# A change to a kernel

A Trainium2 kernel in Tile for eight cores. Each change is traced through the code before it is run; then its result is given, and at the end why.

## The inputs

From the reference program:

~~~python
kernel_name = 'mk_conv_seq_d2_conv_nchw64_9b43a4'
~~~

The reference program's inputs, by name, type and shape, before any split over the cores:

~~~text
x: bfloat16 [8, 64, 64, 64]
L0_conv_g_w: bfloat16 [32, 64]
L0_conv_g_b: bfloat16 [32]
L0_conv_theta_w: bfloat16 [32, 64]
L0_conv_theta_b: bfloat16 [32]
L0_conv_phi_w: bfloat16 [32, 64]
L0_conv_phi_b: bfloat16 [32]
L0_conv_W_w: bfloat16 [64, 32]
L0_conv_W_b: bfloat16 [64]
L0_conv_Wz1_w: bfloat16 [64, 32]
L0_conv_Wz1_b: bfloat16 [64]
L0_conv_mb: bfloat16 [32, 256]
L1_conv_weight: bfloat16 [64, 64]
~~~

## The kernel

This version passes the check below.

~~~python
import concourse.bass as bass
import concourse.tile as tile
from concourse import mybir
from concourse.masks import make_identity
BF = mybir.dt.bfloat16
F32 = mybir.dt.float32
AF = mybir.ActivationFunctionType
OP = mybir.AluOpType
C = 64
N = 4096
CI = 32
NT = 8
NJ = 32
G = 2
K2 = 85.0
DL = -95.0
def input_shard_spec():
    return {"x": (("core_a", "core_b", "hbm"), None, None, None)}
def kernel(tc, ins, outs):
    nc = tc.nc
    out = outs[0]
    groups = [list(range(8))]
    scale = float(CI) ** -0.5
    with (
        tc.sbuf_pool(name="const", bufs=1) as cp,
        tc.sbuf_pool(name="work", bufs=2) as wp,
        tc.sbuf_pool(name="epool", bufs=10) as ep,
        tc.psum_pool(name="ps", bufs=2) as ps,
        tc.psum_pool(name="pacc", bufs=1) as pacc,
        tc.psum_pool(name="pc", bufs=1) as pcp,
        tc.psum_pool(name="ptp", bufs=1) as ptp,
        tc.psum_pool(name="pm", bufs=1) as pm,
    ):
        xin = ins["x"].rearrange("b c h w -> (b c) (h w)")
        col = lambda n: ins[n].rearrange("(c o) -> c o", o=1)
        ttb = cp.tile([32, 65], BF, name="ttb")
        ppb = cp.tile([32, 65], BF, name="ppb")
        xq = cp.tile([128, N], BF, name="xq")
        nc.scalar.dma_start(out=ttb[:, 0:64], in_=ins["L0_conv_theta_w"][:, :])
        nc.sync.dma_start(out=ppb[:, 0:64], in_=ins["L0_conv_phi_w"][:, :])
        nc.scalar.dma_start(out=ttb[:, 64:65], in_=col("L0_conv_theta_b"))
        nc.sync.dma_start(out=xq[0:64, 0:512], in_=xin[:, 0:512])
        nc.scalar.dma_start(out=xq[0:64, 512:1024], in_=xin[:, 512:1024])
        nc.sync.dma_start(out=xq[0:64, 1024:2560], in_=xin[:, 1024:2560])
        mbc = cp.tile([32, 256], BF, name="mbc")
        nc.scalar.dma_start(out=ppb[:, 64:65], in_=col("L0_conv_phi_b"))
        nc.scalar.dma_start(out=mbc[:], in_=ins["L0_conv_mb"][:, :])
        nc.sync.dma_start(out=xq[0:64, 2560:4096], in_=xin[:, 2560:4096])
        wg = cp.tile([96, 64], BF, name="wg")
        gw = cp.tile([64, 32], BF, name="gw")
        vmb = cp.tile([128, 2, 33], BF, name="vmb")
        wwst = cp.tile([64, 64], BF, name="wwst")
        w1 = cp.tile([64, 64], BF, name="w1")
        bst = cp.tile([128, 8], BF, name="bst")
        nc.gpsimd.dma_start(out=wg[0:32, :], in_=ins["L0_conv_g_w"][:, :])
        nc.gpsimd.dma_start(out=wwst[:, 0:32], in_=ins["L0_conv_W_w"][:, :])
        nc.gpsimd.dma_start(out=wwst[:, 32:64], in_=ins["L0_conv_Wz1_w"][:, :])
        nc.sync.dma_start(out=w1[:], in_=ins["L1_conv_weight"][:, :])
        for r in range(2):
            nc.sync.dma_start(out=bst[r * 64:(r + 1) * 64, 2:3], in_=col("L0_conv_W_b"))
            nc.sync.dma_start(out=bst[r * 64:(r + 1) * 64, 3:4], in_=col("L0_conv_Wz1_b"))
        nc.sync.dma_start(out=bst[0:32, 4:5], in_=col("L0_conv_g_b"))
        warm = cp.tile([128, 1], F32, name="warm")
        nc.vector.memset(warm[:], 0.0)
        nc.scalar.activation(warm[:], warm[:], AF.Exp)
        nc.vector.memset(xq[64:128, 0:512], 1.0)
        nc.vector.memset(xq[64:128, 512:N], 1.0)
        lu = cp.tile([64, 128], BF, name="lu")
        kb = cp.tile([128, 256], BF, name="kb")
        U = cp.tile([128, N], BF, name="U")
        lb = cp.tile([32, 128], BF, name="lb")
        pw = pm.tile([128, 512], F32, name="pmt2", tag="pm")
        nc.tensor.matmul(pw[0:64, 0:65], ppb[:, 0:64], ttb[:], start=True, stop=True)
        nc.vector.tensor_copy(lu[:, 0:64], pw[0:64, 0:64])
        nc.vector.tensor_scalar(lu[:, 64:128], pw[0:64, 64:65].to_broadcast([64, 64]), 1.0 / 64, None, OP.mult)
        def u_step(t, p, eng):
            nc.tensor.matmul(p, lu[:], xq[0:64, t * 512:(t + 1) * 512], start=True, stop=True)
        def u_evac(t, p, eng):
            sl = slice(t * 512, (t + 1) * 512)
            if eng == "v":
                nc.vector.tensor_copy(U[:, sl], p)
            else:
                nc.scalar.copy(U[:, sl], p)
        ident = cp.tile([128, 128], BF, name="ident")
        make_identity(nc, ident[:])
        for k in range(0, 8, G):
            pt = ps.tile([128, G * 512], F32, name="st", tag="s")
            for b, t in enumerate(range(k, min(8, k + G))):
                u_step(t, pt[:, b * 512:(b + 1) * 512], None)
            for b, t in enumerate(range(k, min(8, k + G))):
                u_evac(t, pt[:, b * 512:(b + 1) * 512], "v" if t % 2 == 0 else "s")
        nc.vector.tensor_copy(lb[:, 0:64], ppb[:, 0:64])
        nc.vector.tensor_scalar(lb[:, 64:128], ppb[:, 64:65].to_broadcast([32, 64]), 1.0 / 64, None, OP.mult)
        pk = pm.tile([128, 512], F32, name="pmt2", tag="pm")
        nc.tensor.matmul(pk[:, 0:256], lb[:], mbc[:], start=True, stop=True)
        nc.vector.tensor_scalar(kb[:], pk[:, 0:256], scale, None, OP.mult)
        vg = cp.tile([128, NJ, 33], BF, name="vg")
        nc.gpsimd.memset(vg[:, :, 32:33], 1.0)
        nc.gpsimd.memset(vmb[:, :, 32:33], 1.0)
        mbT = pm.tile([128, 512], BF, name="pmt", tag="pm")
        nc.tensor.transpose(mbT[:, 0:32], mbc[:, 0:128], ident[0:32, 0:32])
        nc.tensor.transpose(mbT[:, 32:64], mbc[:, 128:256], ident[0:32, 0:32])
        nc.tensor.transpose(mbT[0:64, 64:128], wwst[:], ident[0:64, 0:64])
        nc.tensor.transpose(mbT[0:64, 128:160], wg[0:32, :], ident[0:32, 0:32])
        ww = cp.tile([64, 128], BF, name="ww")
        nc.vector.tensor_copy(gw[:], mbT[0:64, 128:160])
        nc.vector.tensor_copy(vmb[:, :, 0:32], mbT[:, 0:64].rearrange("p (k c) -> p k c", c=32))
        nc.vector.tensor_copy(ww[:, 0:64], mbT[0:64, 64:128])
        nc.vector.tensor_copy(ww[:, 64:128], mbT[0:64, 64:128])
        for h in range(2):
            pg = pm.tile([128, 512], F32, name="pmt2", tag="pm")
            for j in range(16):
                jj = h * 16 + j
                nc.tensor.matmul(pg[:, j * 32:(j + 1) * 32], xq[0:64, jj * 128:(jj + 1) * 128], gw[:], start=True, stop=True)
            nc.vector.tensor_copy(vg[:, h * 16:(h + 1) * 16, 0:32], pg[:].rearrange("p (j c) -> p j c", c=32))
        pb = pm.tile([128, 512], F32, name="pmt2", tag="pm")
        bf = cp.tile([128, 8], F32, name="bf")
        nc.tensor.matmul(pb[:, 0:1], ww[0:32, :], bst[0:32, 4:5], start=True, stop=True)
        nc.vector.tensor_add(bf[:, 2:3], bst[:, 2:3], bst[:, 3:4])
        nc.vector.tensor_add(bf[:, 3:4], bf[:, 2:3], pb[:, 0:1])
        zbias = bf[:, 3:4]
        ident2 = cp.tile([64, 128], BF, name="ident2")
        nc.gpsimd.tensor_copy(ident2[:, 0:64], ident[0:64, 0:64])
        nc.gpsimd.tensor_copy(ident2[:, 64:128], ident[0:64, 0:64])
        negone = cp.tile([64, 64], BF, name="negone")
        nc.gpsimd.memset(negone[:], -1.0 / 64)
        zd = cp.tile([128, N], BF, name="zd")
        zk = cp.tile([128, N], BF, name="zk")
        zq = cp.tile([128, N], BF, name="zq")
        nc.gpsimd.memset(zk[64:96, :], 1.0)
        nc.gpsimd.memset(zq[96:128, :], 1.0)
        sel = cp.tile([128, 1], BF, name="sel")
        nc.gpsimd.memset(sel[:], 0.0)
        nc.gpsimd.memset(sel[64:96, :], 1.0)
        wcol = cp.tile([128, NJ], F32, name="wcol")
        cacc = cp.tile([128, NT, 260], F32, name="cacc")
        vc = cp.tile([128, NJ, 65], BF, name="vc")
        nc.gpsimd.memset(vc[:, :, 64:65], 1.0)
        every = cp.tile([128, NT, 8, 256], BF, name="every")
        mine = cp.tile([128, NT, 256], BF, name="mine")
        bcol = cp.tile([128, 4], F32, name="bcol")
        nc.vector.memset(bcol[:, 0:1], K2)
        nc.vector.memset(bcol[:, 1:2], DL)
        nc.vector.memset(bcol[:, 2:3], 0.5 * (DL - K2))
        state = {}
        def scoresA(t, tiles):
            st = ps.tile([128, G * 512], F32, name="st", tag="s")
            qs = slice(t * 512, (t + 1) * 512)
            for b, (kind, j) in enumerate(tiles):
                o = st[:, b * 512:(b + 1) * 512]
                lhs = kb if kind == "b" else U
                nc.tensor.matmul(o, lhs[:, j * 128:(j + 1) * 128], xq[:, qs], start=True, stop=True)
            return st
        def scoresC(t, js, sym):
            st = ps.tile([128, G * 512], F32, name="st", tag="s")
            kk = 128 if sym else 96
            for b, j in enumerate(js):
                nc.tensor.matmul(st[:, b * 512:(b + 1) * 512], zk[0:kk, j * 128:(j + 1) * 128],
                                 zq[0:kk, t * 512:(t + 1) * 512], start=True, stop=True)
            return st
        def expo(st, n, bias=0.0):
            e = ep.tile([128, G * 512], BF, name="e", tag="e")
            nc.scalar.activation(e[:, 0:n * 512], st[:, 0:n * 512], AF.Exp, bias=bias)
            return e
        def pvA(t, e, tiles, last):
            first = t not in state
            if first:
                state[t] = pacc.tile([128, 512], F32, name="acc", tag="acc")
            acc = state[t]
            for b, (kind, j) in enumerate(tiles):
                for it in range(4):
                    off = it * 66 + (33 if kind == "b" else 0)
                    nc.tensor.matmul(acc[:, off:off + 33], e[:, b * 512 + it * 128: b * 512 + (it + 1) * 128],
                                     vmb[:, j, :] if kind == "b" else vg[:, j, :],
                                     start=first, stop=last and b == len(tiles) - 1, skip_group_check=True)
                    first = False
        def pvC(acc, e, js, first, last):
            for b, j in enumerate(js):
                for it in range(4):
                    nc.tensor.matmul(acc[:, it * 65:(it + 1) * 65], e[:, b * 512 + it * 128: b * 512 + (it + 1) * 128],
                                     vc[:, j, :], start=first, stop=last and b == len(js) - 1, skip_group_check=True)
                    first = False
        def epiA(t):
            acc = state[t]
            av = acc[:, 0:264].rearrange("p (i k c) -> p (i k) c", i=4, c=33)
            yy = wp.tile([128, 4, 64], BF, name="yy")
            YY = wp.tile([64, 512], BF, name="YY")
            zsq = wp.tile([64, 512], BF, name="zsq")
            qs = slice(t * 512, (t + 1) * 512)
            def s0():
                rl = wp.tile([128, 8, 1], F32, name="rl")
                nc.vector.reciprocal(rl[:], av[:, :, 32:33])
                nc.vector.tensor_tensor(yy[:].rearrange("p i (k c) -> p (i k) c", c=32), av[:, :, 0:32],
                                        rl[:].to_broadcast([128, 8, 32]), OP.mult)
            def s1():
                p = pm.tile([128, 512], BF, name="pmt", tag="pm")
                for it in range(4):
                    nc.tensor.transpose(p[0:64, it * 128:(it + 1) * 128], yy[:, it, :], ident[:])
                nc.vector.tensor_copy(YY[:], p[0:64, :])
            def s2():
                p = pm.tile([128, 512], F32, name="pmt2", tag="pm")
                nc.tensor.matmul(p[:], ww[:], YY[:], start=True, stop=False)
                nc.tensor.matmul(p[:], ident2[:], xq[0:64, qs], start=False, stop=True)
                nc.vector.tensor_scalar(zd[:, qs], p[:], zbias, None, OP.add)
                nc.gpsimd.tensor_copy(zk[0:64, qs], zd[0:64, qs])
                nc.gpsimd.tensor_copy(zq[0:64, qs], zd[0:64, qs])
                nc.vector.tensor_mul(zsq[:], zd[0:64, qs], zd[0:64, qs])
            def s3():
                p = pm.tile([128, 512], F32, name="pmt2", tag="pm")
                nc.tensor.matmul(p[64:128, :], negone[:], zsq[:], start=True, stop=True)
                nc.vector.tensor_copy(zq[64:96, qs], p[64:96, :])
                nc.vector.tensor_copy(zk[96:128, qs], p[96:128, :])
            def s4():
                p = pm.tile([128, 512], F32, name="pmt2", tag="pm")
                for it in range(4):
                    j = t * 4 + it
                    nc.tensor.matmul(p[:, it * 64:(it + 1) * 64], zd[0:64, j * 128:(j + 1) * 128], w1[:], start=True, stop=True)
                    nc.tensor.matmul(p[:, 256 + it:257 + it], zq[:, j * 128:(j + 1) * 128], sel[:], start=True, stop=True)
                nc.vector.tensor_copy(vc[:, t * 4:(t + 1) * 4, 0:64], p[:, 0:256].rearrange("p (j c) -> p j c", c=64))
                nc.scalar.activation(wcol[:, t * 4:(t + 1) * 4], p[:, 256:260], AF.Exp, bias=bcol[:, 2:3], scale=-0.5)
            return [s0, s1, s2, s3, s4]
        def epiC(t, acc, fresh):
            yo = wp.tile([128, 2, 2, 64], BF, name="yo")
            def s0():
                src = acc
                if not fresh:
                    src = wp.tile([128, 260], F32, name="csum")
                    nc.vector.tensor_tensor(src[:], acc[:, 0:260], cacc[:, t, :], OP.add)
                av = src[:, 0:260].rearrange("p (i c) -> p i c", c=65)
                rl = wp.tile([128, 4, 1], F32, name="rlc")
                nc.vector.reciprocal(rl[:], av[:, :, 64:65])
                for a in range(2):
                    nc.vector.tensor_tensor(yo[:, :, a, :], av[:, 2 * a:2 * a + 2, 0:64],
                                            rl[:, 2 * a:2 * a + 2].to_broadcast([128, 2, 64]), OP.mult)
            def s1():
                p = pm.tile([128, 512], BF, name="pmt", tag="pm")
                for h in range(2):
                    nc.tensor.transpose(p[:, h * 128:(h + 1) * 128], yo[:, h].rearrange("p a c -> p (a c)"), ident[:])
                for a in range(2):
                    pr = slice(a * 64, (a + 1) * 64)
                    nc.vector.tensor_tensor(mine[pr, t, :], p[pr, 0:256], zd[pr, t * 512 + a * 256: t * 512 + (a + 1) * 256], OP.add)
            def s2():
                with tc.collective(replica_groups=groups, shared_outs=[every[:, t]], sems=1) as cc:
                    (recv,) = cc.sems
                    inc = cc.remote_dma_broadcast_einops(every[:, t], mine[:, t], remote_sem=recv, repeat="R p f -> S p R f")
                    cc.wait_inc(recv, inc, acquire=[every[:, t]])
                ov = out.rearrange("r c h w -> c r (h w)")
                for a in range(2):
                    (nc.sync if a == 0 else nc.gpsimd).dma_start(
                        out=ov[:, :, t * 512 + a * 256: t * 512 + (a + 1) * 256], in_=every[a * 64:(a + 1) * 64, t])
            return [s0, s1, s2]
        LAG = 2
        agenda = {}
        def at(n, f):
            agenda.setdefault(n, []).append(f)
        def emit_A(n, t, g):
            tl = [("b", 0), ("b", 1)] + [("a", j) for j in range(NJ)]
            tiles = tl[g * G:(g + 1) * G]
            last = g == 16
            e = expo(scoresA(t, tiles), len(tiles))
            at(n + LAG, lambda: pvA(t, e, tiles, last))
            if last:
                for k, f in enumerate(epiA(t)):
                    at(n + LAG + k, f)
        csess = {}
        pairs = {}
        def emit_C(n, kind, t, u, half, first, last):
            js = [u * 4 + half * 2, u * 4 + half * 2 + 1]
            sym = kind == "sym"
            e = expo(scoresC(t, js, sym), 2, bias=bcol[:, 0:1] if sym else bcol[:, 1:2])
            d = e
            if sym:
                d = ep.tile([128, G * 512], BF, name="es", tag="es", bufs=4)
                for b, j in enumerate(js):
                    nc.vector.tensor_scalar(d[:, b * 512:(b + 1) * 512], e[:, b * 512:(b + 1) * 512],
                                            wcol[:, j:j + 1], wcol[:, j:j + 1], OP.mult, OP.mult)
            key = (kind == "rev", t, u if kind == "rev" else None)
            def direct():
                if first:
                    csess[key] = pcp.tile([128, 512], F32, name="accC", tag="accC")
                pvC(csess[key], d, js, first, last)
                if last:
                    if kind != "rev" and t < NT - 1:
                        nc.vector.tensor_copy(cacc[:, t, :], csess[key][:, 0:260])
            at(n + LAG + (1 if sym else 0), direct)
            if last and (kind == "rev" or t == NT - 1):
                def fin():
                    for k, f in enumerate(epiC(t, csess[key], kind != "rev")):
                        at(cur[0] + k, f) if k else f()
                at(n + LAG, fin)
            if sym:
                pairs.setdefault((t, u), []).append(e)
                if half == 1:
                    es = pairs[(t, u)]
                    et = ep.tile([128, 4, 512], BF, name="et", tag="et", bufs=3)
                    def trans(h):
                        pt = ptp.tile([128, 2, 512], BF, name="pT", tag="pT")
                        for i in range(2):
                            it = h * 2 + i
                            for jj in range(4):
                                nc.tensor.transpose(pt[:, i, jj * 128:(jj + 1) * 128],
                                                    es[jj // 2][:, (jj % 2) * 512 + it * 128:(jj % 2) * 512 + (it + 1) * 128], ident[:])
                        for i in range(2):
                            w = wcol[:, t * 4 + h * 2 + i: t * 4 + h * 2 + i + 1]
                            nc.vector.tensor_scalar(et[:, h * 2 + i, :], pt[:, i, :], w, w, OP.mult, OP.mult)
                    def pvt():
                        p = pm.tile([128, 512], F32, name="pmt2", tag="pm")
                        first = True
                        for it in range(4):
                            for jj in range(4):
                                nc.tensor.matmul(p[:, jj * 65:(jj + 1) * 65], et[:, it, jj * 128:(jj + 1) * 128],
                                                 vc[:, t * 4 + it, :], start=first, stop=it == 3, skip_group_check=True)
                                first = False
                        nc.vector.tensor_tensor(cacc[:, u, :], p[:, 0:260], cacc[:, u, :], OP.add)
                    at(n + LAG, lambda: trans(0))
                    at(n + LAG + 1, lambda: trans(1))
                    at(n + LAG + 3, pvt)
        def c_groups(t):
            res = []
            sess = [("non", t, t)] + [("sym" if t < NT - 1 else "non", t, u) for u in range(t)]
            for k, (kind, tt, u) in enumerate(sess):
                for half in range(2):
                    res.append((kind, tt, u, half, k == 0 and half == 0, k == len(sess) - 1 and half == 1))
            if t == NT - 1:
                for u in range(t):
                    for half in range(2):
                        res.append(("rev", u, t, half, half == 0, half == 1))
            return res
        slots = []
        for t in range(NT):
            for g in range(17):
                slots.append((t * 17 + g, 0, ("A", t, g)))
            cg = c_groups(t)
            for k, c in enumerate(cg):
                slots.append(((t + 1) * 17 + 6 + k * 17.0 / len(cg) if t < NT - 1 else (t + 1) * 17 + 6 + k * 0.01, 1 + k, ("C",) + c))
        slots.sort(key=lambda q: (q[0], q[1]))
        cur = [0]
        n = 0
        while n < len(slots) or agenda:
            cur[0] = n
            if n < len(slots):
                item = slots[n][2]
                if item[0] == "A":
                    emit_A(n, item[1], item[2])
                else:
                    kind, t, u, half, first, last = item[1:]
                    if kind == "rev":
                        emit_C(n, kind, t, u, half, first, last)
                    else:
                        emit_C(n, kind, t, u, half, first, last)
            fs = agenda.get(n, [])
            k = 0
            while k < len(fs):
                fs[k]()
                k += 1
            agenda.pop(n, None)
            n += 1
~~~

## The check

Each version is built for the chip and then run in the instruction-level simulator with its race detector on. The run must end, and the outputs must be finite and agree with the reference within bounds. A version can fail by a data race, a semaphore race, a deadlock, NaN or inf, wrong values, a read of memory that it has not written, or a refusal by the build. The simulator fills memory that was never written with NaN and refuses most reads of bytes that still belong to an earlier tile. Tile gives a tile its slot at its first write; tiles of one tag take their slots in the order in which the code first writes them, while other ready work may be reordered; a deadlock over slots is found when the kernel is built. The race detector takes semaphore waits and drains, with what follows from them, as order. Queue order serves between TensorE's matmuls and transposes, except in the row-tile case below; on another engine it does not order a compute instruction's write after an earlier compute instruction's read, whatever the distance. It also counts as data races, when nothing orders them, two engines on one PSUM bank and 32-partition quadrant, reads included; two matmuls from different row tiles of one tiling mode into one bank and quadrant; and two Pool instructions in which different Q7 cores both read or both write the same 16 partitions, the cores being counted from each operand's start partition. A wait on an engine's compute instruction covers its earlier compute instructions. Most reads of SBUF or PSUM bytes last written under another tensor's name are refused, padding included.

## Change 1, to the kernel above

~~~diff
--- before.py
+++ after.py
@@ -28,8 +28,7 @@
         tc.psum_pool(name="ps", bufs=2) as ps,
         tc.psum_pool(name="pacc", bufs=1) as pacc,
         tc.psum_pool(name="pc", bufs=1) as pcp,
-        tc.psum_pool(name="ptp", bufs=1) as ptp,
-        tc.psum_pool(name="pm", bufs=1) as pm,
+        tc.psum_pool(name="pm", bufs=2) as pm,
     ):
         xin = ins["x"].rearrange("b c h w -> (b c) (h w)")
         col = lambda n: ins[n].rearrange("(c o) -> c o", o=1)
@@ -240,81 +239,102 @@
                     pr = slice(a * 64, (a + 1) * 64)
                     nc.vector.tensor_tensor(mine[pr, t, :], p[pr, 0:256], zd[pr, t * 512 + a * 256: t * 512 + (a + 1) * 256], OP.add)
             def s2():
-                with tc.collective(replica_groups=groups, shared_outs=[every[:, t]], sems=1) as cc:
-                    (recv,) = cc.sems
-                    inc = cc.remote_dma_broadcast_einops(every[:, t], mine[:, t], remote_sem=recv, repeat="R p f -> S p R f")
-                    cc.wait_inc(recv, inc, acquire=[every[:, t]])
+                recv = cc.sems[t]
+                inc = cc.remote_dma_broadcast_einops(every[:, t], mine[:, t], remote_sem=recv, repeat="R p f -> S p R f")
+                cc.wait_inc(recv, inc, acquire=[every[:, t]])
                 ov = out.rearrange("r c h w -> c r (h w)")
                 for a in range(2):
-                    (nc.sync if a == 0 else nc.gpsimd).dma_start(
+                    nc.sync.dma_start(
                         out=ov[:, :, t * 512 + a * 256: t * 512 + (a + 1) * 256], in_=every[a * 64:(a + 1) * 64, t])
             return [s0, s1, s2]
         LAG = 2
-        agenda = {}
-        def at(n, f):
-            agenda.setdefault(n, []).append(f)
+        BUDGET = 900
+        mustrun = {}
+        chains = []
+        cnt = [0]
+        def chain(ready, units, prio):
+            cnt[0] += 1
+            chains.append([prio, cnt[0], ready, list(units)])
+            chains.sort(key=lambda q: (q[0], q[1]))
         def emit_A(n, t, g):
             tl = [("b", 0), ("b", 1)] + [("a", j) for j in range(NJ)]
             tiles = tl[g * G:(g + 1) * G]
             last = g == 16
             e = expo(scoresA(t, tiles), len(tiles))
-            at(n + LAG, lambda: pvA(t, e, tiles, last))
-            if last:
-                for k, f in enumerate(epiA(t)):
-                    at(n + LAG + k, f)
+            def run():
+                pvA(t, e, tiles, last)
+                if last:
+                    f = epiA(t)
+                    f[0]()
+                    chain(cur[0] + 1, [(264, f[1], 1), (526, f[2], 1), (263, f[3], 1), (200, f[4], 1)], 0)
+            mustrun.setdefault(n + LAG, []).append((140, run))
+            return 526
         csess = {}
+        sess_left = {}
+        sess_closed = set()
+        open_sess = []
         pairs = {}
         def emit_C(n, kind, t, u, half, first, last):
             js = [u * 4 + half * 2, u * 4 + half * 2 + 1]
             sym = kind == "sym"
-            e = expo(scoresC(t, js, sym), 2, bias=bcol[:, 0:1] if sym else bcol[:, 1:2])
+            e = expo(scoresC(t, js, sym), 2, bias=K2 if sym else DL)
             d = e
             if sym:
-                d = ep.tile([128, G * 512], BF, name="es", tag="es", bufs=4)
+                d = ep.tile([128, G * 512], BF, name="es", tag="es", bufs=8)
                 for b, j in enumerate(js):
                     nc.vector.tensor_scalar(d[:, b * 512:(b + 1) * 512], e[:, b * 512:(b + 1) * 512],
                                             wcol[:, j:j + 1], wcol[:, j:j + 1], OP.mult, OP.mult)
-            key = (kind == "rev", t, u if kind == "rev" else None)
+            key = (kind == "rev", t)
+            sess_left[key] = sess_left.get(key, 0) + 1
+            if last:
+                sess_closed.add(key)
             def direct():
-                if first:
+                fst = key not in csess
+                if fst:
                     csess[key] = pcp.tile([128, 512], F32, name="accC", tag="accC")
-                pvC(csess[key], d, js, first, last)
-                if last:
+                    open_sess.append(key)
+                sess_left[key] -= 1
+                done = sess_left[key] == 0 and key in sess_closed
+                pvC(csess[key], d, js, fst, done)
+                if done:
+                    open_sess.remove(key)
                     if kind != "rev" and t < NT - 1:
                         nc.vector.tensor_copy(cacc[:, t, :], csess[key][:, 0:260])
-            at(n + LAG + (1 if sym else 0), direct)
-            if last and (kind == "rev" or t == NT - 1):
-                def fin():
-                    for k, f in enumerate(epiC(t, csess[key], kind != "rev")):
-                        at(cur[0] + k, f) if k else f()
-                at(n + LAG, fin)
-            if sym:
-                pairs.setdefault((t, u), []).append(e)
-                if half == 1:
-                    es = pairs[(t, u)]
-                    et = ep.tile([128, 4, 512], BF, name="et", tag="et", bufs=3)
-                    def trans(h):
-                        pt = ptp.tile([128, 2, 512], BF, name="pT", tag="pT")
-                        for i in range(2):
-                            it = h * 2 + i
-                            for jj in range(4):
-                                nc.tensor.transpose(pt[:, i, jj * 128:(jj + 1) * 128],
-                                                    es[jj // 2][:, (jj % 2) * 512 + it * 128:(jj % 2) * 512 + (it + 1) * 128], ident[:])
-                        for i in range(2):
-                            w = wcol[:, t * 4 + h * 2 + i: t * 4 + h * 2 + i + 1]
-                            nc.vector.tensor_scalar(et[:, h * 2 + i, :], pt[:, i, :], w, w, OP.mult, OP.mult)
-                    def pvt():
-                        p = pm.tile([128, 512], F32, name="pmt2", tag="pm")
-                        first = True
-                        for it in range(4):
-                            for jj in range(4):
-                                nc.tensor.matmul(p[:, jj * 65:(jj + 1) * 65], et[:, it, jj * 128:(jj + 1) * 128],
-                                                 vc[:, t * 4 + it, :], start=first, stop=it == 3, skip_group_check=True)
-                                first = False
-                        nc.vector.tensor_tensor(cacc[:, u, :], p[:, 0:260], cacc[:, u, :], OP.add)
-                    at(n + LAG, lambda: trans(0))
-                    at(n + LAG + 1, lambda: trans(1))
-                    at(n + LAG + 3, pvt)
+                    else:
+                        f = epiC(t, csess[key], kind != "rev")
+                        f[0]()
+                        chain(cur[0] + 1, [(140, f[1], 1), (0, f[2], 1)], 0)
+            direct.key = key
+            if not sym:
+                chain(n + LAG, [(264, direct, 0)], 1)
+                return 526
+            pairs.setdefault((t, u), []).append((e, direct))
+            if half == 1:
+                es = [q[0] for q in pairs[(t, u)]]
+                d0, d1 = [q[1] for q in pairs[(t, u)]]
+                et = ep.tile([128, 4, 512], BF, name="et", tag="et", bufs=3)
+                def trans(h):
+                    pt = pm.tile([128, 2, 512], BF, name="pT", tag="pm")
+                    for i in range(2):
+                        it = h * 2 + i
+                        for jj in range(4):
+                            nc.tensor.transpose(pt[:, i, jj * 128:(jj + 1) * 128],
+                                                es[jj // 2][:, (jj % 2) * 512 + it * 128:(jj % 2) * 512 + (it + 1) * 128], ident[:])
+                    for i in range(2):
+                        w = wcol[:, t * 4 + h * 2 + i: t * 4 + h * 2 + i + 1]
+                        nc.vector.tensor_scalar(et[:, h * 2 + i, :], pt[:, i, :], w, w, OP.mult, OP.mult)
+                def pvt():
+                    p = pm.tile([128, 512], F32, name="pmt2", tag="pm")
+                    first = True
+                    for it in range(4):
+                        for jj in range(4):
+                            nc.tensor.matmul(p[:, jj * 65:(jj + 1) * 65], et[:, it, jj * 128:(jj + 1) * 128],
+                                             vc[:, t * 4 + it, :], start=first, stop=it == 3, skip_group_check=True)
+                            first = False
+                    nc.vector.tensor_tensor(cacc[:, u, :], p[:, 0:260], cacc[:, u, :], OP.add)
+                    assert (False, u) in csess and (False, u) not in open_sess
+                chain(n + LAG, [(528, lambda: trans(0), 0), (264, d0, 0), (528, lambda: trans(1), 0), (264, d1, 1), (528, pvt, 1)], 1)
+            return 526
         def c_groups(t):
             res = []
             sess = [("non", t, t)] + [("sym" if t < NT - 1 else "non", t, u) for u in range(t)]
@@ -332,26 +352,42 @@
                 slots.append((t * 17 + g, 0, ("A", t, g)))
             cg = c_groups(t)
             for k, c in enumerate(cg):
-                slots.append(((t + 1) * 17 + 6 + k * 17.0 / len(cg) if t < NT - 1 else (t + 1) * 17 + 6 + k * 0.01, 1 + k, ("C",) + c))
+                slots.append(((t + 1) * 17 + 7 + k * 17.0 / len(cg) if t < NT - 1 else (t + 1) * 17 + 7 + k * 0.01, 1 + k, ("C",) + c))
         slots.sort(key=lambda q: (q[0], q[1]))
         cur = [0]
         n = 0
-        while n < len(slots) or agenda:
-            cur[0] = n
-            if n < len(slots):
-                item = slots[n][2]
-                if item[0] == "A":
-                    emit_A(n, item[1], item[2])
-                else:
-                    kind, t, u, half, first, last = item[1:]
-                    if kind == "rev":
-                        emit_C(n, kind, t, u, half, first, last)
-                    else:
-                        emit_C(n, kind, t, u, half, first, last)
-            fs = agenda.get(n, [])
-            k = 0
-            while k < len(fs):
-                fs[k]()
-                k += 1
-            agenda.pop(n, None)
-            n += 1
+        with (
+            tc.collective(replica_groups=groups, shared_outs=[every[:]], sems=8) as cc,
+            tc.manual_schedule(engines={mybir.EngineType.PE, mybir.EngineType.Activation, mybir.EngineType.DVE}),
+        ):
+            while n < len(slots) or chains or mustrun:
+                cur[0] = n
+                used = 0
+                if n < len(slots):
+                    item = slots[n][2]
+                    used += emit_A(n, item[1], item[2]) if item[0] == "A" else emit_C(n, *item[1:])
+                for cost, f in mustrun.pop(n, []):
+                    f()
+                    used += cost
+                progress = True
+                while progress:
+                    progress = False
+                    backlog = sum(u[0] for c in chains for u in c[3])
+                    for c in list(chains):
+                        if c[2] > n:
+                            continue
+                        cost, f, gap = c[3][0]
+                        fkey = getattr(f, "key", None)
+                        if fkey is not None and open_sess and open_sess[0] != fkey:
+                            continue
+                        if c[0] > 0 and used + cost > BUDGET + backlog / 12:
+                            continue
+                        c[3].pop(0)
+                        if not c[3]:
+                            chains.remove(c)
+                        f()
+                        used += cost
+                        c[2] = n + gap
+                        progress = True
+                        break
+                n += 1
~~~

### Trace

1. Hunks, in order.
 - Pools: `ptp` is dropped and `pm` goes to `bufs=2`.
 - `epiC.s2`: one outer collective, `cc.sems[t]`, both output DMAs on `nc.sync`.
 - `agenda` becomes `mustrun` (pvA two slots later) and budgeted `chains`.
 - `emit_C`: float biases, `es` bufs 8, session gating through `open_sess`, `pT` in tag `pm`, pvt as a chain unit.
 - C slots start at +7 instead of +6.
 - Main loop: `BUDGET + backlog / 12`, under `tc.manual_schedule` for PE, Activation and DVE.

2. PSUM. Banks: `ps` 2×2, `pacc` 1, `pc` 1, `pm` 2, total 8. `pT` is 2×512 bf16 = 2 KiB, one bank. Each `pm` tile is written and evacuated inside one closure, so it fits.

3. Float bias. `bias=K2 if sym else DL` replaces `bcol` columns. The Trainium skill says an ACTIVATE's scale and bias may be immediates or [128,1] pointers. How the builder handles a float other than 0.0 is not printed, so a small doubt remains.

4. Collective. `every[:, t]` is written once per `t`, each `t` has its own semaphore, and `acquire=[every[:, t]]` precedes the two reads on sync. No semaphore serves two `t`. The printed lines close this.

5. Epilogue timing. A(7,16) is slot 185, so its `f[0]` runs at 187 and s1..s4 at 188..191. The first C of t=7 is slot 192. `zk`, `zq` and `vc` are therefore written before they are read.

6. Does the accumulator session order hold? `open_sess[0] != fkey` skips directs of a later session, so `accC` (one buffer) is never reopened early. The price is that later directs wait, and each holds its `e` tile (`epool`, bufs=10).

7. Can more than 10 `e` tiles be live? A pair's two `e` tiles are read by both trans(0) and trans(1), so they live until trans(1). A "non" tile is read only by its direct (`d = e`). A slot starts with 526, plus 140 if slot n-2 was an A. A 528 unit on a C-only slot needs backlog ≥ 1848, after an A slot ≥ 3528.

8. First trips: C of t=0 at slots 25 and 34 run at 27 and 36. Pair (1,0), emitted at 54 and 59, gets trans0 at 61 (1054 ≤ 1076) and d0 at 62. trans1 waits until 70, when backlog is 1848 and 1054 ≤ 1054. Live tiles stay few.

9. Middle trip, t=3: (3,1) emitted at 100 and 103, trans0 at 111, d0 at 112, trans1 at 113, d1 at 114. About 8 `e` tiles are live at most, so this fits.

10. Tail. C of t=6 has nons at 169 and 171 and pairs at 173/175, 177/180, 182/184, 186/187, 188/189, 190/191. Then slots 192..207 are 16 "non" of t=7 and 208..221 are "rev". The last six sym tiles and the following nons have no A slots between them. Carrying the loop forward gives:
 - 184: trans1 and d1 of (6,0); 185: its pvt; 186: trans0 of (6,1).
 - 187: backlog 7061 with the epilogue; d0 and trans1 of (6,1) (1458 ≤ 1466).
 - 188: epilogue 264, d1 (6,1). 189: epilogue 526, nothing else fits. 190: 263, then pvt (6,1). 191: 200, then trans0 and d0 of (6,2); backlog ends at 7656.

11. Each later slot adds a 264 non.
 - 192: trans1, d1 of (6,2) (backlog 7128).
 - 193: pvt (6,2); trans0 of (6,3) would reach 1582 > 1472.
 - 194: trans0, d0 of (6,3). 195: trans1, d1 (backlog 5808).
 - 196: pvt (6,3). 197: trans0, d0 of (6,4) (1318 ≤ 1340).
 - 198: trans1 of (6,4); d1 would reach 1318 > 1296.
 - 199: d1 of (6,4); trans0 of (6,5) 1318 > 1296, refused.
 - 200: pvt (6,4) (1054 ≤ 1318); trans0 1582, refused.
 - 201: trans0 of (6,5); d0 1318 > 1252, refused.
 Session 6 is still open, since d0 and d1 of (6,5) are pending, so no direct of t=7 has run.

12. Count of `e` tiles. At 195: (6,3), (6,4), (6,5) and four nons, 10. At 198: (6,4), (6,5) and seven nons, 11; trans1 of (6,4) comes in the same slot and does not need exp(198), so that one resolves. At 200: (6,5)'s two and nons 192..200, nine, again 11, and slots 200 and 201 release none.

13. Does something on PE then wait for exp(200)? exp(200) needs an `e` slot, freed first by trans1 of (6,5), which comes no earlier than the chain phase of slot 202. PE order is fixed by `manual_schedule`. In slot 202 `scoresC` is issued before the chains. Its `st` tile (tag `s`, bufs 2) needs the slot of scores(200), which exp(200) must read first. So scores(202) waits for exp(200), exp(200) for trans1 (6,5), and trans1 stands behind scores(202) on PE. The cycle closes. With the PE order fixed by `manual_schedule`, the transpose cannot slip ahead.

14. Other places. `et` (3) and `es` (8) stay within their counts: at slot 200 `es` holds only (6,5)'s two. The pvt assertion holds, as a session's directs run only after earlier sessions close.

15. Weighing. The slot cycle over `e` follows from the printed numbers on every schedule that keeps the manual order, and the build should find it. A refusal of the float biases would be met sooner, but no printed line supports it. The forecast is a deadlock.

Verdict before the run: it deadlocks (chance of passing: 10 in 100).

### Result

The version deadlocked.

~~~text
concourse.bass_interp.DeadlockException: Deadlock detected!
Tile e_4013 (needed by I-4014, InstActivation from kernel.py::162) is waiting for a slot of tag 'e' (without tag= or offset=, a tile's tag is its name) of pool 'epool' (bufs=10); all of that tag's slots are held by e_3773, e_3803, e_3842, e_3866, e_3889, e_3913, e_3937, e_3960, e_3984, e_4000.
Tile st_4049 (needed by I-4050, InstMatmult from kernel.py::157) is waiting for a slot of tag 's' of pool 'ps' (bufs=2); all of that tag's slots are held by st_4010, st_4033.
If the tiles on a line above must be live at the same time, raise bufs= for their tag or give some of them another tag.
Core 0, ins I-4037, InstActivation from kernel.py::162 deadlocked waiting for instruction I-4014, InstActivation from kernel.py::162 to start in instruction I-4037
Core 0, ins I-4051, InstMatmult from kernel.py::157 deadlocked waiting for instruction I-4050, InstMatmult from kernel.py::157 to start in instruction I-4051
Core 0, ins I-4053, InstActivation from kernel.py::162 deadlocked waiting for instruction I-4050, InstMatmult from kernel.py::157 to complete in instruction I-4053
Core 0, ins I-4053, InstActivation from kernel.py::162 deadlocked waiting for instruction I-4051, InstMatmult from kernel.py::157 to complete in instruction I-4053
Core 0, ins I-4053, InstActivation from kernel.py::162 deadlocked waiting for instruction I-4037, InstActivation from kernel.py::162 to start in instruction I-4053
Core 0, ins I-4054, InstMatmult from kernel.py::179 deadlocked waiting for instruction I-4051, InstMatmult from kernel.py::157 to start in instruction I-4054
Core 0, ins I-4055, InstMatmult from kernel.py::179 deadlocked waiting for instruction I-4054, InstMatmult from kernel.py::179 to start in instruction I-4055
Core 0, ins I-4056, InstMatmult from kernel.py::179 deadlocked waiting for instruction I-4054, InstMatmult from kernel.py::179 to start in instruction I-4056
[cut]
~~~

## Trying a fix

Steps 12 and 13 found it. I-4014 is exp(200) wanting `e_4013`; `e_3773` and `e_3803` are the pair (6,5), the other eight holders nons 192..199; `st_4049` is scores(202). The message is cut after I-4056. A repair can supply more `e` slots; `epool` has SBUF to spare.

~~~diff
--- before.py
+++ after.py
@@ -25,5 +25,5 @@
         tc.sbuf_pool(name="const", bufs=1) as cp,
         tc.sbuf_pool(name="work", bufs=2) as wp,
-        tc.sbuf_pool(name="epool", bufs=10) as ep,
+        tc.sbuf_pool(name="epool", bufs=16) as ep,
         tc.psum_pool(name="ps", bufs=2) as ps,
         tc.psum_pool(name="pacc", bufs=1) as pacc,
~~~

Carried on, slot 202 runs only d0 of (6,5) and 203 its trans1, so exp(203) makes 14 live `e` tiles; slot 206 reaches 14 again, then the count falls. Sixteen slots cover this. `es`, `et` and `yo` stay within their counts. SBUF grows by 12 KiB to about 162 of 208 KiB per partition. A race in the single collective, hidden so far, is the main remaining risk. Chance of passing: 85 in 100.

The patched version passed the check.

The patched version passed, so sixteen `e` slots cure the deadlock; it was not run on a chip. The run does not measure the counted peak of 14 or the SBUF total, and bears out only that both fit. No order is added and every part of change 1 is kept. The price is 12 KiB more SBUF per partition. The feared race in the single collective did not show.

## Why change 1 failed

The deciding rule, from the code and the message, is that a tile's slot returns only after its last reader, and that here this reader, `trans(1)` of (6,5), stands on PE behind scores(202) in the order fixed by `tc.manual_schedule`, while scores(202) waits for the `st` slot that exp(200) must read first. Before the change ten buffers sufficed, because every `direct` ran at `n + LAG` or one slot later and the transposes by `n + LAG + 1`, with no session gate or budget to hold them back.

On a chip. The build stops while the instructions are being ordered, so no program exists and nothing reaches a chip.

The trace in hindsight. The forecast was right, for the real cause. Steps 11 to 13 decided it. The ids bear them out from slot 192: the gaps between one Exp and the next `st` are 19 ids (`trans` 11 plus `direct` 8), 18 (`pvt`), 19, 19, 18, 19, 11, 8, 18, 11, the very units the trace lists for 192 to 201.

In slot 202 the budget takes d0 but not `trans(1)`: 526 + 264 + 528 = 1318 against 1252. It comes in slot 203, within step 13's "no earlier than".

Step 3's doubt is settled as to the builder: the patched version keeps the float biases. Step 8 has trans0 and d0 of (1,0) too early. In slot 61 the epilogue of t=2, whose last A is slot 55, still runs its s4 and takes 200 first, so trans0 would reach 1254 against 1076. It next fits in slot 67, where slot n-2 is a C, and d0 follows in 68; trans1 at 70 stands, and the forecast does not turn on it.

Step 9's count of about 8 was given without its arithmetic.

To carry over. When a fixed lag becomes a budgeted queue with a gate under a manual PE order, count at the densest stretch the live tiles of each tag, and check that their releasing reader does not stand behind an instruction that waits for that tag.
